# A change to a kernel

A Trainium2 kernel in raw Bass for eight cores. Each change is traced through the code before it is run; then its result is given, and at the end why.

## The inputs

The reference program's inputs, by name, type and shape, before any split over the cores:

~~~text
L0_attn_x: float32 [8, 2048, 1024]
L0_attn_Wq: float32 [1024, 1024]
L0_attn_Wk: float32 [1024, 1024]
L0_attn_Wv: float32 [1024, 1024]
L0_attn_Wo: float32 [1024, 1024]
L0_ffn_cn_w1: float32 [1024, 1024]
L0_ffn_cn_b1: float32 [1024]
L0_ffn_cn_w2: float32 [1024, 512]
L0_ffn_cn_b2: float32 [512]
L0_ffn_cn_w3: float32 [512, 256]
L0_ffn_cn_b3: float32 [256]
L0_ffn_cn_w4: float32 [256, 1]
L0_ffn_cn_b4: float32 [1]
L0_ffn_gc_w1: float32 [1024, 512]
L0_ffn_gc_b1: float32 [512]
L0_ffn_gc_w2: float32 [512, 256]
L0_ffn_gc_b2: float32 [256]
L0_ffn_gc_w3: float32 [256, 1]
L0_ffn_gc_b3: float32 [1]
L0_ffn_adaptive_range: float32 [1]
~~~

## The kernel

This version passes the check below. Parts that the changes do not touch are left out, as marked.

~~~python
import numpy as np
import concourse.bass as bass
import concourse.mybir as mybir
from concourse.bass_utils import run_bass_kernel_spmd
from contextlib import ExitStack
F32 = mybir.dt.float32
F16 = mybir.dt.float16
AF = mybir.ActivationFunctionType
ALU = mybir.AluOpType
AX = mybir.AxisListType
S = 2048
D = 1024
NCH = 8
NTT = 16
NKT = 16
QT = 512
NQT = 4
FT = 256
NF = S // FT
NCY = 3 * NF
NG = NCH * NQT
BATCH = 3
RING = 8
DEN_SCALE = 2048.0
LN_EPS = 1e-5
ATT_EPS = 1e-6
LN_GROUPS = [(0, 2), (2, 4), (4, 8), (8, 12), (12, 16)]
WARM = 32
FILL = [(0, 10), (10, 18), (18, 24)]
QK_AHEAD = 13
QK_FILL = [[2, 1, 3], [2, 1, 3], [0, 0, 0]]
QK_LAST = [[2, 1, 3], [2, 1, 3], [2, 2, 0]]
KV = [1, 5, 10]
def build_nc():
    nc = bass.Bass("TRN2", target_bir_lowering=False)
    x_h = nc.dram_tensor("x", [S, D], F32, kind="ExternalInput")
    wqT = nc.dram_tensor("wqT", [D, D], F32, kind="ExternalInput")
    wkT = nc.dram_tensor("wkT", [D, D], F32, kind="ExternalInput")
    wvT = nc.dram_tensor("wvT", [D, D], F32, kind="ExternalInput")
    woT = nc.dram_tensor("woT", [D, D], F32, kind="ExternalInput")
    w1_h = nc.dram_tensor("w1", [D, D], F32, kind="ExternalInput")
    w2_h = nc.dram_tensor("w2", [D, 512], F32, kind="ExternalInput")
    w3_h = nc.dram_tensor("w3", [512, 256], F32, kind="ExternalInput")
    gw1_h = nc.dram_tensor("gw1", [D, 512], F32, kind="ExternalInput")
    gw2_h = nc.dram_tensor("gw2", [512, 256], F32, kind="ExternalInput")
    ident_s = nc.dram_tensor("ident", [128, 128], F32, kind="ExternalInput")
    bias_s = nc.dram_tensor("bias", [128, 20], F32, kind="ExternalInput")
    sc3_s = nc.dram_tensor("sc3", [1, 3], F32, kind="ExternalInput")
    w4gc_s = nc.dram_tensor("w4gc", [128, 4], F32, kind="ExternalInput")
    out_h = nc.dram_tensor("out", [S, D], F32, kind="ExternalOutput")
    qk_d = nc.dram_tensor("qk_d", [2 * NCH, 128, 2 * S], F16, kind="Internal")
    v_d = nc.dram_tensor("v_d", [S, D], F32, kind="Internal")
    with ExitStack() as ctx:
        def sbt(name, shape, dt=F32):
            return ctx.enter_context(nc.sbuf_tensor(name, shape, dt))
        def sem(name):
            return ctx.enter_context(nc.semaphore(name))
        A = sbt("slotA", [128, 16384])
        B = sbt("slotB", [128, 16384])
        C = sbt("slotC", [128, 16384])
        A16 = A.bitcast(F16)
        B16 = B.bitcast(F16)
        C16 = C.bitcast(F16)
        wblk = [sbt("wblk0", [128, 1024]), sbt("wblk1", [128, 1024])]
        co = sbt("co", [128, 6 * FT])
        ident = sbt("identb", [128, 128])
        bias = sbt("biasb", [128, 20])
        sc3 = sbt("sc3b", [128, 3])
        w4gc = sbt("w4gcb", [128, 4])
        ones16 = sbt("ones16", [128, 64], F16)
        small = sbt("small", [128, 240])
        ps = [ctx.enter_context(nc.psum_tensor(f"sc{i}", [128, 1024], F32)) for i in range(3)]
        acc_b = ctx.enter_context(nc.psum_tensor("accp", [128, 512], F32))
        den_b = ctx.enter_context(nc.psum_tensor("denp", [128, 512], F32))
        bank = [ps[i // 2][:, (i % 2) * 512:(i % 2) * 512 + 512] for i in range(6)]
        bank += [acc_b[:, :], den_b[:, :]]
        acc = [acc_b, den_b]
        th, ka, kb, km, al, be = (co[:, i * FT:(i + 1) * FT] for i in range(6))
        x_in = [sem(f"x_in{r}") for r in range(8)]
        ident_in = sem("ident_in")
        const_in = sem("const_in")
        w1_in = [sem("w1_in0"), sem("w1_in1")]
        w2_in = sem("w2_in")
        w3_in = sem("w3_in")
        gw_in = sem("gw_in")
# ... lines 86 to 93 left out
        out_st = [sem("out_st0"), sem("out_st1")]
        ms_done = sem("ms_done")
        bn_done = sem("bn_done")
        ag_done = sem("ag_done")
# ... lines 98 to 129 left out
        wvh_done = sem("wvh_done")
        wvl_done = sem("wvl_done")
        vprj_done = sem("vprj_done")
        va_done = sem("va_done")
        wbh_done = sem("wbh_done")
        wbl_done = sem("wbl_done")
        prj_done = sem("prj_done")
        qkhi_done = sem("qkhi_done")
        qklo_done = sem("qklo_done")
        wos_done = sem("wos_done")
        sc_done = sem("sc_done")
        sig_done = sem("sig_done")
        av_done = sem("av_done")
        asum_done = sem("asum_done")
        raw_done = sem("raw_done")
        dhi_done = sem("dhi_done")
        dlo_done = sem("dlo_done")
        den_done = sem("den_done")
        rcp_done = sem("rcp_done")
        nrm_done = sem("nrm_done")
        ahi_done = sem("ahi_done")
        alo_done = sem("alo_done")
        wo_done = sem("wo_done")
        res_done = sem("res_done")
        tw_done = sem("tw_done")
        oadd_done = sem("oadd_done")
        block = ctx.enter_context(nc.Block())
        xn_hi = A16[:, 0:16384]
        xn_lo = A16[:, 16384:32768]
        xhv = xn_hi.rearrange("p (c t) -> p c t", c=NCH)
        xlv = xn_lo.rearrange("p (c t) -> p c t", c=NCH)
        wo_hi = A16[:, 0:8192]
        wo_lo = A16[:, 8192:16384]
        xre = [A[:, 8192 + r * 1024: 9216 + r * 1024] for r in range(2)]
        rest = [A[:, 10240 + r * 1024: 11264 + r * 1024] for r in range(2)]
        outt = [A[:, 12288 + r * 1024: 13312 + r * 1024] for r in range(2)]
        asum = [A[:, 14336 + r * 1024: 15360 + r * 1024] for r in range(2)]
        den_hi = co.bitcast(F16)[:, 2048:3072]
        den_lo = A16[:, 22528:23552]
        raw = co[:, 0:512]
        recip = co[:, 512:1024]
        x_sb = [B[:, r * 1024:(r + 1) * 1024] for r in range(8)]
        w1_st = [[B[:, r * 2048 + e * 1024: r * 2048 + (e + 1) * 1024] for e in range(2)] for r in range(2)]
        gw1_sb = B[:, 4096:8192]
        w3_st = B[:, 4096:5120]
        gw2_sb = co[:, 0:1024]
        xnt = [B[:, 8192 + r * 1024: 9216 + r * 1024] for r in range(2)]
        axn = B[:, 10240:11264]
        tmp = axn
        vst = [B[:, 11264 + r * 512: 11776 + r * 512] for r in range(4)]
        w16 = [(B16[:, o:o + 1024], B16[:, o + 1024:o + 2048]) for o in (26624, 28672)]
        qkst = [B16[:, 30720:31744], B16[:, 31744:32768]]
        u_sb = B[:, 0:2048]
        v_uv = B[:, 2048:4096]
# ... lines 184 to 221 left out
        def sums_upto(i):
            return (i // NKT) * 15 + max(i % NKT, 1)
        def batch_of(n):
            return (n * NKT + NKT - 1) // BATCH
        def ln_group(t):
            return [t < hi for _, hi in LN_GROUPS].index(True)
        def x_tile(t):
            return bass.AP(x_h, t * 128 * 1024, [[1024, 128], [1, 1024]])
        def rows(src, kc, n):
            return bass.AP(src, kc * 128 * n, [[n, 128], [1, n]])
        def chunks(src, nk, n):
            return bass.AP(src, 0, [[n, 128], [128 * n, nk], [1, n]])
        def v_cols(i):
            return bass.AP(wvT, (i % 2) * 512 * D + (i // 2) * 512, [[D, 128], [128 * D, 4], [1, 512]])
        def qk_fill(f, c, k):
            tile = QK_FILL if f + 1 < NF else QK_LAST
            flat = tile[0] + tile[1] + tile[2]
            ahead = 2 * QK_AHEAD + 2 + f * sum(QK_FILL[0] + QK_FILL[1] + QK_FILL[2])
            lo = ahead + sum(flat[:3 * c + k])
            return lo, lo + flat[3 * c + k]
        def qk_ends(f, c, gaps):
            lo, hi = qk_fill(f, c, gaps[0])[0], qk_fill(f, c, gaps[-1])[1]
            return range(lo // 2, hi // 2)
        def qk_store(g):
            return bass.AP(qk_d, (g // 4) * 128 * 2 * S + (g % 4) * QT, [[2 * S, 128], [S, 2], [1, QT]])
        def qk_rows(n):
            return bass.AP(qk_d, n * 128 * 2 * S, [[2 * S, 128], [1, 2 * S]])
        def v_pair(pair):
            return bass.AP(v_d, pair * 128, [[D, 128], [128 * D, NKT], [1, 128]])
        def pair_cols(src, pair):
            return bass.AP(src, pair * 128, [[D, 128], [128 * D, 8], [1, 128]])
        def two(a):
            return a.unsqueeze(1).broadcast_to([128, 2, FT])
        def as2(a):
            return a.rearrange("p (c t) -> p c t", c=2)
        @block.sync
        def _(sp):
# ... lines 259 to 299 left out
            def pair_loads(pair):
                r = pair % 2
                sp.dma_start(q_hl[r], qk_rows(2 * pair)).then_inc(qkv_in[r], 16)
                sp.dma_start(k_hl[r], qk_rows(2 * pair + 1)).then_inc(qkv_in[r], 16)
                sp.dma_start(v_sb[r].rearrange("p (t o) -> p t o", t=NKT),
                             v_pair(pair)).then_inc(qkv_in[r], 16)
            for g in range(8 * NCH):
# ... lines 307 to 324 left out
                if g + 1 == qk_fill(NF - 1, 0, 0)[0] // 2:
# ... lines 326 to 331 left out
                    pair_loads(1)
            sp.wait_ge(prj_done, 8 * NCH)
            for kc in range(6):
                if kc >= 2:
                    sp.wait_ge(wos_done, 2 * (kc - 1))
                sp.dma_start(xre[kc % 2], rows(woT, kc, D)).then_inc(wo_in[kc % 2], 16)
            for r in range(2):
                sp.wait_ge(qk_st[r], 16 * 4 * NCH)
            for pair in range(2, NCH):
                sp.wait_ge(sc_done, 64 * (pair - 1))
# ... lines 342 to 364 left out
        def _(pool):
            pool.wait_ge(xnt_done, 2)
            pool.tensor_tensor(axn, xnt[0], xnt[1], ALU.add).then_inc(axn_done, 1)
            for t in range(2, NTT):
                pool.wait_ge(xnt_done, t + 1)
                pool.wait_ge(axn_done, t - 1)
                pool.tensor_tensor(axn, axn, xnt[t % 2], ALU.add).then_inc(axn_done, 1)
        @block.tensor
        def _(pe):
            def transposes(t):
                pe.wait_ge(xnt_done, t + 1)
                if t >= 2:
                    pe.wait_ge(xlo_done, t - 1)
                for c in range(NCH):
                    tp = pe.transpose(ps[t % 2][:, c * 128:(c + 1) * 128],
                                      xnt[t % 2][:, c * 128:(c + 1) * 128], ident[:, :])
                tp.then_inc(xtp_done, 1)
# ... lines 382 to 398 left out
            def queries_keys(lo, hi, f=None):
                for hh in range(lo, hi):
# ... lines 401 to 419 left out
                    if part == 1:
                        mm.then_inc(prj_done, 1)
            def layer1(f, lo, hi):
                for u in range(lo, hi):
# ... lines 424 to 462 left out
            pe.wait_ge(axn_done, 15)
            pe.wait_ge(ms_done, 3)
            pe.wait_ge(va_done, 2 * NTT - 1)
            for c in range(NCH):
# ... lines 467 to 497 left out
            for f in range(NF):
                for c in range(3):
# ... lines 500 to 519 left out
                    queries_keys(*qk_fill(f, c, 0), f)
                    if c == 2 and f + 1 < NF:
                        layer1(f + 1, *FILL[0])
                    for kc in range(4):
# ... lines 524 to 526 left out
                        for oc in range(2):
# ... lines 528 to 532 left out
                            if kc == 3:
                                mm.then_inc(c3_done, 1)
                    if c == 0 and f > 0:
                        pe.wait_ge(kv_done, 10 * f)
                        for h in range(2):
                            hs = slice(h * 128, (h + 1) * 128)
                            pe.matmul(bank[7][:, 2 * h:2 * h + 1], km[0:1, hs], one[0:1, :],
                                      start=True, stop=True)
                            mm = pe.matmul(bank[7][:, 2 * h + 1:2 * h + 2], ka[0:1, hs], one[0:1, :],
                                           start=True, stop=True)
                        mm.then_inc(abt_done, 1)
                    queries_keys(*qk_fill(f, c, 1), f)
                    if c == 2 and f + 1 < NF:
                        layer1(f + 1, *FILL[1])
                    pe.wait_ge(sp_done, 7 * (cy + 1))
# ... lines 548 to 555 left out
                    queries_keys(*qk_fill(f, c, 2), f)
                    if c == 2 and f + 1 < NF:
                        layer1(f + 1, *FILL[2])
            def score_step(i):
                kt, qc, pair = i % NKT, (i // NKT) % NQT, i // 64
                q, k = q_hl[pair % 2], k_hl[pair % 2]
                b = ps[i % 3]
# ... lines 563 to 566 left out
                else:
                    pe.wait_ge(qklo_done, 8 * NCH - 2 + 2 * min(i, 1))
                kh, kl = slice(kt * 128, (kt + 1) * 128), slice(S + kt * 128, S + (kt + 1) * 128)
                qh, ql = slice(qc * QT, (qc + 1) * QT), slice(S + qc * QT, S + (qc + 1) * QT)
                pe.matmul(b[:, 0:512], k[0:64, kh], q[0:64, qh], start=True, stop=False)
                pe.matmul(b[:, 512:1024], k[64:128, kh], q[64:128, qh], start=True, stop=False)
                pe.matmul(b[:, 0:512], k[0:64, kl], q[0:64, qh], start=False, stop=False)
                pe.matmul(b[:, 512:1024], k[64:128, kl], q[64:128, qh], start=False, stop=False)
                pe.matmul(b[:, 0:512], k[0:64, kh], q[0:64, ql], start=False, stop=True)
                pe.matmul(b[:, 512:1024], k[64:128, kh], q[64:128, ql],
                          start=False, stop=True).then_inc(sc_done, 1)
            def value_step(i):
                kt, n, pair = i % NKT, i // NKT, i // 64
                v, w, b = v_sb[pair % 2], sig[i % RING], acc[n % 2]
                pe.wait_ge(sig_done, i + 1)
                if kt == 0 and n == 1:
                    pe.wait_ge(ab_done, NF)
                elif kt == 0 and n > 1:
                    pe.wait_ge(rcp_done, n - 1)
                pe.matmul(b[0:64, :], v[:, kt * 128: kt * 128 + 64], w[:, 0:512],
                          start=(kt == 0), stop=(kt == NKT - 1))
                pe.matmul(b[64:128, :], v[:, kt * 128 + 64: kt * 128 + 128], w[:, 512:1024],
                          start=(kt == 0), stop=(kt == NKT - 1)).then_inc(av_done, 1)
            def denominators(n):
                pe.wait_ge(dlo_done, n + 1)
                pe.wait_ge(raw_done, n + 1)
                b = acc[n % 2]
                pe.matmul(b[0:64, :], ones16[:, :], den_hi[:, 0:512], start=True, stop=False)
                pe.matmul(b[64:128, :], ones16[:, :], den_hi[:, 512:1024], start=True, stop=False)
                pe.matmul(b[0:64, :], ones16[:, :], den_lo[:, 0:512], start=False, stop=True)
                pe.matmul(b[64:128, :], ones16[:, :], den_lo[:, 512:1024],
                          start=False, stop=True).then_inc(den_done, 1)
            steps = NG * NKT
            ended = 0
            for b in range((steps + BATCH - 1) // BATCH + 1):
                for i in range(b * BATCH, min((b + 1) * BATCH, steps)):
                    score_step(i)
                if b == 1:
                    pe.wait_ge(kv_done, 10 * NF)
                    for h in range(2):
                        hs = slice(h * 128, (h + 1) * 128)
                        pe.matmul(bank[7][:, 2 * h:2 * h + 1], km[0:1, hs], one[0:1, :],
                                  start=True, stop=True)
                        mm = pe.matmul(bank[7][:, 2 * h + 1:2 * h + 2], ka[0:1, hs], one[0:1, :],
                                       start=True, stop=True)
                    mm.then_inc(abt_done, 1)
                for i in range(max(b - 1, 0) * BATCH, min(b * BATCH, steps)):
                    value_step(i)
                if ended < NG and b - 1 == batch_of(ended) + 2:
                    denominators(ended)
                    ended += 1
            pe.wait_ge(wos_done, 16)
            pe.wait_ge(sig_done, NG * NKT)
            for t in range(NTT):
                if t == 1:
                    denominators(NG - 1)
                if t >= 3:
                    pe.wait_ge(oadd_done, t - 2)
                pe.wait_ge(alo_done, 29 + t // 4)
                for h in range(2):
                    for kc in range(NCH):
                        o = kc * S + t * 128
                        w = kc * 1024 + h * 512
                        b = bank[2 * (t % 3) + h]
                        pe.matmul(b, at_hi[:, o:o + 128], wo_hi[:, w:w + 512],
                                  start=(kc == 0), stop=False)
                        pe.matmul(b, at_hi[:, o:o + 128], wo_lo[:, w:w + 512],
                                  start=False, stop=False)
                        mm = pe.matmul(b, at_lo[:, o:o + 128], wo_hi[:, w:w + 512],
                                       start=False, stop=(kc == NCH - 1))
                    if h == 1 or t == NTT - 1:
                        mm.then_inc(wo_done, 1)
        @block.vector
        def _(dve):
            dve.memset(ones16[:, :], 1.0 / DEN_SCALE).then_inc(ms_done, 1)
            dve.memset(inv_s, 1.0 / S).then_inc(ms_done, 1)
            dve.memset(one, 1.0).then_inc(ms_done, 1)
            def stats(t):
                g = ln_group(t)
                r = t - LN_GROUPS[g][0]
                dve.wait_ge(x_in[t % 8], 16 * (t // 8 + 1))
                for h in range(2):
                    dve.bn_stats(bnst[:, r * 12 + h * 6: r * 12 + h * 6 + 6],
                                 x_sb[t % 8][:, h * 512:(h + 1) * 512]).then_inc(bn_done, 1)
                dve.wait_ge(bn_done, 2 * (t + 1))
                if g > 0 and r == 0:
                    dve.wait_ge(lnv, 7 * g)
                dve.bn_aggr(mv[:, 2 * r:2 * r + 2], bnst[:, r * 12:(r + 1) * 12]).then_inc(ag_done, 1)
            def scales(g):
                lo, hi = LN_GROUPS[g]
                gs, k = slice(lo, hi), hi - lo
                ve, r0, lt = ve4[:, 0:k], r04[:, 0:k], lt4[:, 0:k]
                dve.wait_ge(ag_done, hi)
                dve.tensor_scalar(ve, mvv[:, 0:k, 1], LN_EPS, None, ALU.add).then_inc(lnv, 1)
                dve.wait_ge(std_done, g + 1)
                dve.reciprocal(r0, std4[:, 0:k]).then_inc(lnv, 1)
                dve.wait_ge(lnv, 7 * g + 2)
                dve.tensor_tensor(lt, r0, r0, ALU.mult).then_inc(lnv, 1)
                dve.wait_ge(lnv, 7 * g + 3)
                dve.tensor_tensor(lt, lt, ve, ALU.mult).then_inc(lnv, 1)
                dve.wait_ge(lnv, 7 * g + 4)
                dve.tensor_scalar(lt, lt, -0.5, 1.5, ALU.mult, ALU.add).then_inc(lnv, 1)
                dve.wait_ge(lnv, 7 * g + 5)
                dve.tensor_tensor(rstd[:, gs], r0, lt, ALU.mult).then_inc(lnv, 1)
                dve.wait_ge(lnv, 7 * g + 6)
                dve.scalar_tensor_tensor(nmr[:, gs], mvv[:, 0:k, 0], -1.0, rstd[:, gs],
                                         ALU.mult, ALU.mult).then_inc(lnv, 1)
            def low_half(t):
                ts_ = slice(t * 128, (t + 1) * 128)
                dve.wait_ge(xhi_done, t + 1)
                dve.tensor_tensor(xlv[:, :, ts_], ps[t % 2].ap().rearrange("p (c t) -> p c t", c=NCH),
                                  xhv[:, :, ts_], ALU.subtract).then_inc(xlo_done, 1)
            def value_weights(i):
                h, ks = i // 4, slice((i % 4) * 1024, (i % 4 + 1) * 1024)
                dve.wait_ge(wvh_done, i + 1)
                dve.tensor_tensor(wv_lo[h][:, ks], wv_st[h][:, ks], wv_hi[h][:, ks],
                                  ALU.subtract).then_inc(wvl_done, 1)
            stats(0)
            stats(1)
            scales(0)
            stats(2)
            stats(3)
            low_half(0)
            scales(1)
            for i in range(4):
                value_weights(i)
            for t in range(4, NTT):
                stats(t)
                if t % 4 == 3:
                    scales(ln_group(t))
                if t > 4:
                    low_half(t - 4)
            for t in range(NTT - 4, NTT):
                low_half(t)
                if t < NTT - 2:
                    value_weights(2 * (t - (NTT - 4)) + 4)
                    value_weights(2 * (t - (NTT - 4)) + 5)
            dve.wait_ge(w2_in, 16)
            dve.wait_ge(wvl_done, 8)
            dve.tensor_copy(w2_hl[0], w2_st).then_inc(w2s_done, 1)
            dve.wait_ge(w2s_done, 1)
            dve.tensor_tensor(w2_hl[1], w2_st, w2_hl[0], ALU.subtract).then_inc(w2s_done, 1)
            def low_weights(n):
                dve.wait_ge(wbh_done, n + 1)
                dve.tensor_tensor(w16[n % 2][1], wblk[n % 2][:, :], w16[n % 2][0],
                                  ALU.subtract).then_inc(wbl_done, 1)
            def low_results(g):
                st = qkst[g % 2]
                dve.wait_ge(qkhi_done, g + 1)
                dve.tensor_tensor(st[:, QT:2 * QT], bank[g % 4], st[:, 0:QT],
                                  ALU.subtract).then_inc(qklo_done, 1)
                if g % 4 == 0 and g // 4 + 1 < 2 * NCH:
                    low_weights(g // 4 + 1)
            def combine(j):
# ... lines 721 to 730 left out
                dve.tensor_copy(m_hi[0][j], wa).then_inc(mspl_done, 1)
                dve.tensor_tensor(tmp, wc, wa, ALU.subtract if first else ALU.add).then_inc(mtmp_done, 1)
                dve.wait_ge(mspl_done, 6 * j + 1)
                dve.tensor_tensor(m_lo[0][j], wa, m_hi[0][j], ALU.subtract).then_inc(mspl_done, 1)
                dve.wait_ge(mspl_done, 6 * j + 2)
                dve.wait_ge(mtmp_done, 2 * j + 1)
                if first:
                    dve.scalar_tensor_tensor(wa, wa, -1.0, wc, ALU.mult,
                                             ALU.subtract).then_inc(mtmp_done, 1)
                else:
                    dve.tensor_tensor(wa, wc, wa, ALU.subtract).then_inc(mtmp_done, 1)
                for m, src in ((1, tmp), (2, wa)):
                    if m == 2:
                        dve.wait_ge(mtmp_done, 2 * j + 2)
                    dve.tensor_copy(m_hi[m][j], src).then_inc(mspl_done, 1)
                    dve.wait_ge(mspl_done, 6 * j + 2 * m + 1)
                    dve.tensor_tensor(m_lo[m][j], src, m_hi[m][j], ALU.subtract).then_inc(mspl_done, 1)
            def net_tables():
                dve.wait_ge(const_in, 48)
                for r in range(4):
                    dve.wait_ge(v_st[r], 16 * 8)
                for kc in range(2):
                    dve.tensor_copy(w3g_rep[:, kc * 128:(kc + 1) * 128],
                                    w4gc[:, 2 + kc:3 + kc].broadcast_to([128, 128])).then_inc(rep_done, 1)
                dve.tensor_scalar(b4h, sc3[:, 0:1], 0.5, None, ALU.mult).then_inc(rep_done, 1)
                dve.tensor_scalar(gb3h, sc3[:, 1:2], 0.5, None, ALU.mult).then_inc(rep_done, 1)
                dve.tensor_scalar(coef_a, sc3[:, 2:3], 0.3, None, ALU.mult).then_inc(rep_done, 1)
                dve.tensor_scalar(coef_t, sc3[:, 2:3], 0.7, None, ALU.mult).then_inc(rep_done, 1)
            def late_weights():
                dve.wait_ge(w3_in, 16)
                dve.tensor_copy(w3_hl[0], w3_st).then_inc(w2s_done, 1)
                dve.wait_ge(w2s_done, 3)
                dve.tensor_tensor(w3_hl[1], w3_st, w3_hl[0], ALU.subtract).then_inc(w2s_done, 1)
                w4 = w4gc[:, 0:2].unsqueeze(2).broadcast_to([128, 2, 128])
                w4h = w4_hl[0].rearrange("p (c o) -> p c o", c=2)
                dve.tensor_copy(w4h, w4).then_inc(w2s_done, 1)
                dve.wait_ge(w2s_done, 5)
                dve.tensor_tensor(w4_hl[1].rearrange("p (c o) -> p c o", c=2), w4, w4h,
                                  ALU.subtract).then_inc(w2s_done, 1)
            def sums(f):
                fs = slice(f * FT, (f + 1) * FT)
# ... lines 772 to 780 left out
                dve.tensor_tensor(t4[:, 2:4, :], xhv[:, 2:4, fs], xhv[:, 6:8, fs],
                                  ALU.subtract).then_inc(s1t_done, 1)
                dve.wait_ge(s1t_done, k + 1)
                dve.tensor_tensor(t4[:, 0:2, :], t4[:, 0:2, :], xlv[:, 0:2, fs],
# ... lines 785 to 792 left out
                dve.tensor_tensor(t4[:, 2:4, :], t4[:, 2:4, :], xlv[:, 6:8, fs],
                                  ALU.subtract).then_inc(s1t_done, 1)
            def sums_split(f):
                dve.wait_ge(s1t_done, 6 * (f + 1))
                if f > 0:
                    dve.wait_ge(a_done, 24 * (f - 1) + 22)
                else:
                    dve.wait_ge(axn_done, 15)
                dve.tensor_copy(s1_hl[0], tmp).then_inc(s1_done, 1)
                dve.wait_ge(s1_done, 2 * f + 1)
                dve.tensor_tensor(s1_hl[1], tmp, s1_hl[0], ALU.subtract).then_inc(s1_done, 1)
            def adds(f, lo, hi):
                for u in range(lo, hi):
# ... lines 806 to 818 left out
            def split(pc, dst, o):
                cy, k = pc // 7, pc % 7
                dve.wait_ge(ge_done, 14 * cy + 2 * (k + 1))
                dve.tensor_tensor(dst[1][:, o:o + 512], gring[pc % 3], dst[0][:, o:o + 512],
                                  ALU.subtract).then_inc(sp_done, 1)
            def mix(f, c, q):
                pc = 7 * (3 * f + c) + q
# ... lines 826 to 833 left out
                if c == 1:
                    dve.tensor_tensor(dst, v, two(ka), ALU.mult).then_inc(mixt_done, 1)
                    dve.wait_ge(mixt_done, n + 1)
                    dve.tensor_tensor(dst, dst, u, ALU.add).then_inc(mix_done, 1)
                else:
# ... lines 839 to 841 left out
                    else:
                        dve.wait_ge(s1_done, 2 * min(f + 2, NF))
                    dve.tensor_tensor(dst, v, two(be), ALU.mult).then_inc(mixt_done, 1)
                    dve.tensor_tensor(part, u, two(al), ALU.mult).then_inc(mixt_done, 1)
                    dve.wait_ge(mixt_done, n + 2)
                    dve.tensor_tensor(dst, dst, part, ALU.add).then_inc(mix_done, 1)
            def couple(f, c):
# ... lines 849 to 857 left out
                elif c == 1:
                    dve.tensor_scalar(kb, th, coef_a, coef_b, ALU.mult,
                                      ALU.add).then_inc(kv_done, 1)
                    dve.wait_ge(kv_done, k + 1)
                    dve.tensor_tensor(km, ka, kb, ALU.mult).then_inc(kv_done, 1)
                    dve.tensor_tensor(be, ka, kb, ALU.add).then_inc(kv_done, 1)
                    dve.wait_ge(kv_done, k + 2)
                    dve.tensor_scalar(al, km, -1.0, 1.0, ALU.mult,
                                      ALU.add).then_inc(kv_done, 1)
                else:
                    dve.tensor_scalar(kb, th, coef_a, coef_b, ALU.mult,
                                      ALU.add).then_inc(kv_done, 1)
                    dve.wait_ge(kv_done, k + 1)
                    dve.tensor_tensor(km, kb, be, ALU.mult).then_inc(kv_done, 1)
                    dve.tensor_tensor(ka, kb, al, ALU.mult).then_inc(kv_done, 1)
                    dve.wait_ge(kv_done, k + 2)
                    dve.tensor_tensor(km, al, km,
                                      ALU.subtract).then_inc(kv_done, 1)
                    dve.wait_ge(kv_done, k + 3)
                    dve.tensor_tensor(ka, be, ka, ALU.add).then_inc(kv_done, 1)
# ... lines 878 to 890 left out
            dve.wait_ge(rep_done, 6)
            dve.tensor_tensor(coef_b, coef_t, thg, ALU.mult).then_inc(gcoef_done, 1)
            dve.wait_ge(gcoef_done, 1)
            dve.tensor_scalar(coef_b, coef_b, 0.1, None, ALU.add).then_inc(gcoef_done, 1)
# ... lines 895 to 937 left out
            def scale_tables():
                dve.wait_ge(ab_done, NF)
                dve.tensor_tensor(s_x, abv[:, :, 0], rstd, ALU.mult).then_inc(fin_done, 1)
                dve.tensor_tensor(s_t, abv[:, :, 1], rstd, ALU.mult).then_inc(fin_done, 1)
                dve.tensor_tensor(b_p, abv[:, :, 0], abv[:, :, 1], ALU.add).then_inc(fin_done, 1)
                dve.tensor_tensor(b_m, abv[:, :, 0], abv[:, :, 1], ALU.subtract).then_inc(fin_done, 1)
                dve.wait_ge(fin_done, 4)
                dve.tensor_scalar(s_x, s_x, 1.0, None, ALU.add).then_inc(fin_done, 1)
                dve.tensor_scalar(s_tn, s_t, -1.0, None, ALU.mult).then_inc(fin_done, 1)
                dve.tensor_tensor(b_p, b_p, nmr, ALU.mult).then_inc(fin_done, 1)
                dve.tensor_tensor(b_m, b_m, nmr, ALU.mult).then_inc(fin_done, 1)
            def split_wo(kc):
                ks = slice(kc * 1024, (kc + 1) * 1024)
                dve.wait_ge(wo_in[kc % 2], 16 * (kc // 2 + 1))
                dve.tensor_copy(wo_hi[:, ks], xre[kc % 2]).then_inc(wos_done, 1)
                dve.wait_ge(wos_done, 2 * kc + 1)
                dve.tensor_tensor(wo_lo[:, ks], xre[kc % 2], wo_hi[:, ks],
                                  ALU.subtract).then_inc(wos_done, 1)
            def normalise(n):
                dve.wait_ge(den_done, n + 1)
                dve.reciprocal(recip, acc[n % 2][:, :]).then_inc(rcp_done, 1)
                dve.wait_ge(rcp_done, n + 1)
                dve.wait_ge(raw_done, n + 1)
                dve.tensor_tensor(recip, raw, recip, ALU.mult).then_inc(nrm_done, 1)
                o = (n // NQT) * S + (n % NQT) * QT
                dve.wait_ge(nrm_done, n + 1)
                dve.tensor_copy(at_hi[:, o:o + QT], recip).then_inc(ahi_done, 1)
                dve.wait_ge(ahi_done, n + 1)
                dve.tensor_tensor(at_lo[:, o:o + QT], recip, at_hi[:, o:o + QT],
                                  ALU.subtract).then_inc(alo_done, 1)
            def low_sums(n):
                dve.wait_ge(dhi_done, n + 1)
                dve.scalar_tensor_tensor(den_lo, asum[n % 2], DEN_SCALE, den_hi,
                                         ALU.mult, ALU.subtract).then_inc(dlo_done, 1)
            dve.wait_ge(prj_done, 8 * NCH)
            for n in range(NG):
                part = asum[n % 2]
                for kt in range(1, NKT):
                    i = n * NKT + kt
                    dve.wait_ge(sig_done, i + 1)
                    if kt == 1:
                        dve.scalar_tensor_tensor(part, sig[(i - 1) % RING], ATT_EPS / 128.0, sig[i % RING],
                                                 ALU.add, ALU.add).then_inc(asum_done, 1)
                    else:
                        dve.wait_ge(asum_done, n * 15 + kt - 1)
                        dve.tensor_tensor(part, part, sig[i % RING], ALU.add).then_inc(asum_done, 1)
                    if kt == 4 and n > 0:
                        low_sums(n - 1)
                    if kt == 10 and n > 0:
                        normalise(n - 1)
                if n == 0:
                    scale_tables()
                if n < 8:
                    split_wo(n)
            low_sums(NG - 1)
            normalise(NG - 1)
            for t in range(NTT):
                r = t % 2
                dve.wait_ge(res_done, 2 * (t + 1))
                for k, (dst, src, s) in enumerate(((0, 2, s_t), (3, 1, s_t), (1, 3, s_tn), (2, 0, s_tn))):
                    dve.scalar_tensor_tensor(rest[r][:, dst * 256:(dst + 1) * 256],
                                             xre[r][:, src * 256:(src + 1) * 256], s[:, t:t + 1],
                                             rest[r][:, dst * 256:(dst + 1) * 256],
                                             ALU.mult, ALU.add).then_inc(tw_done, 1)
                dve.wait_ge(tw_done, 4 * (t + 1))
                dve.wait_ge(wo_done, t + 1)
                if t >= 2:
                    dve.wait_ge(out_st[r], 16 * (t // 2))
                if t + 1 < NTT:
                    dve.tensor_tensor(outt[r], ps[t % 3][:, :], rest[r], ALU.add).then_inc(oadd_done, 1)
# ... lines 1008 to 1014 left out
        def _(act):
            def normal(t):
                act.wait_ge(x_in[t % 8], 16 * (t // 8 + 1))
                act.wait_ge(lnv, 7 * (ln_group(t) + 1))
                if t >= 2:
                    act.wait_ge(xtp_done, t - 1)
                    act.wait_ge(axn_done, max(t - 2, 1))
                act.activation(xnt[t % 2], x_sb[t % 8], AF.Identity, bias=nmr[:, t:t + 1],
                               scale=rstd[:, t:t + 1]).then_inc(xnt_done, 1)
            def high_half(t):
                ts_ = slice(t * 128, (t + 1) * 128)
                act.wait_ge(xtp_done, t + 1)
                act.copy(xhv[:, :, ts_],
                         ps[t % 2].ap().rearrange("p (c t) -> p c t", c=NCH)).then_inc(xhi_done, 1)
            def deviations(g):
                act.wait_ge(lnv, 7 * g + 1)
                k = LN_GROUPS[g][1] - LN_GROUPS[g][0]
                act.activation(std4[:, 0:k], ve4[:, 0:k], AF.Sqrt).then_inc(std_done, 1)
            def value_weights(i):
                h, ks = i // 4, slice((i % 4) * 1024, (i % 4 + 1) * 1024)
                act.wait_ge(wv_in[i // 2], 16)
                act.copy(wv_hi[h][:, ks], wv_st[h][:, ks]).then_inc(wvh_done, 1)
            def values_out(i):
                act.wait_ge(vprj_done, i + 1)
                if i >= 4:
                    act.wait_ge(v_st[i % 4], 16 * (i // 4))
                act.copy(vst[i % 4], bank[4 + i % 4]).then_inc(va_done, 1)
            def high_weights(n):
                act.wait_ge(blk_in[n % 2], 16 * (n // 2 + 1))
                if n >= 2:
                    act.wait_ge(prj_done, 4 * (n - 1))
                act.copy(w16[n % 2][0], wblk[n % 2][:, :]).then_inc(wbh_done, 1)
            def high_results(g):
                act.wait_ge(prj_done, g + 1)
                if g >= 2:
                    act.wait_ge(qk_st[g % 2], 16 * (g // 2))
                act.copy(qkst[g % 2][:, 0:QT], bank[g % 4]).then_inc(qkhi_done, 1)
                if g % 4 == 0 and g // 4 + 1 < 2 * NCH:
                    high_weights(g // 4 + 1)
            act.wait_ge(ms_done, 3)
            act.activation(thg, one, AF.Sqrt)
            deviations(0)
            normal(0)
            normal(1)
            high_half(0)
            deviations(1)
            for i in range(4):
                value_weights(i)
            for t in range(NTT):
                if t + 2 < NTT:
                    if t % 4 == 2:
                        deviations(ln_group(t + 2))
                    normal(t + 2)
                if t + 1 < NTT:
                    high_half(t + 1)
                if t in (10, 11):
                    value_weights(2 * t - 16)
                    value_weights(2 * t - 15)
                values_out(t)
            high_weights(0)
            for t in range(NTT):
                values_out(NTT + t)
            def p1_copies(f, lo, hi):
                for u in range(lo, hi):
                    if u % 3 == 0:
                        k = 8 * f + u // 3
                        act.wait_ge(a_done, 24 * f + u + 1)
                        if k >= 2:
                            act.wait_ge(uv_done, 2 * (k - 1))
                        act.copy(p1sb[k % 2], bank[u % 4][:, 0:FT]).then_inc(p1c_done, 1)
            def gelu_pair(cy, k):
                pc = 7 * cy + k
                f, c = cy // 3, cy % 3
                for e in range(2):
# ... lines 1089 to 1113 left out
                    else:
                        hi, o = g3_hl[0], e * FT
                    if cy > 0 and e == 0:
                        if k < 4:
                            act.wait_ge(c2_done, 4 * cy)
# ... lines 1119 to 1124 left out
            def ab_copy(f):
                act.wait_ge(abt_done, f + 1)
                act.copy(ab[:, 4 * f:4 * f + 4], bank[7][:, 0:4]).then_inc(ab_done, 1)
# ... lines 1128 to 1143 left out
            act.wait_ge(rep_done, 6)
            act.activation(thg, bank[7][:, 0:1], AF.Tanh, bias=gb3h, scale=0.5).then_inc(gact_done, 1)
            p1_copies(0, 0, 24)
            for r in range(4):
# ... lines 1148 to 1151 left out
            for f in range(NF):
                for c in range(3):
# ... lines 1154 to 1157 left out
                    for g in qk_ends(f, c, [0]):
                        high_results(g)
                    if c == 2 and more:
                        p1_copies(f + 1, *FILL[0])
                    gelu_pair(cy, 6)
                    if c == 0 and f > 0:
                        ab_copy(f - 1)
                    if c == 2 and more:
                        p1_copies(f + 1, *FILL[1])
                        for k in range(3):
                            gelu_pair(cy + 1, k)
                    if c == 2 and not more:
                        for g in qk_ends(f, c, [1, 2]):
                            high_results(g)
                    act.wait_ge(c4_done, cy + 1)
                    if cy > 0:
                        act.wait_ge(kv_done, 10 * ((cy - 1) // 3) + KV[(cy - 1) % 3])
                    act.activation(th, bank[6][:, 0:FT], AF.Tanh, bias=b4h, scale=0.5).then_inc(th_done, 1)
                    if c < 2:
                        for k in range(4):
                            gelu_pair(cy + 1, k)
                        for g in qk_ends(f, c, [1, 2]):
                            high_results(g)
                    elif more:
                        p1_copies(f + 1, *FILL[2])
                        gelu_pair(cy + 1, 3)
            def raw_copy(n):
                act.wait_ge(av_done, NKT * (n + 1))
                if n > 0:
                    act.wait_ge(nrm_done, n)
                act.copy(raw, acc[n % 2][:, :]).then_inc(raw_done, 1)
            def high_sums(n):
                act.wait_ge(asum_done, 15 * (n + 1))
                if n > 0:
                    act.wait_ge(den_done, n)
                act.activation(den_hi, asum[n % 2], AF.Identity, scale=DEN_SCALE).then_inc(dhi_done, 1)
            taken = 0
            for i in range(NG * NKT):
                act.wait_ge(sc_done, i + 1)
                if i >= RING:
                    act.wait_ge(av_done, i - RING + 1)
                    act.wait_ge(asum_done, sums_upto(i - RING))
                act.activation(sig[i % RING], ps[i % 3][:, :], AF.Sigmoid, scale=0.125).then_inc(sig_done, 1)
                if i == 2 * BATCH - 1:
                    ab_copy(NF - 1)
                if i % NKT == 5 and i > NKT:
                    high_sums(i // NKT - 1)
                if taken < NG and i == (batch_of(taken) + 2) * BATCH - 1:
                    raw_copy(taken)
                    taken += 1
            high_sums(NG - 1)
            raw_copy(NG - 1)
            act.wait_ge(fin_done, 8)
            for t in range(NTT):
                r = t % 2
                act.wait_ge(xre_in[r], 16 * (t // 2 + 1))
                if t == 1:
                    act.wait_ge(den_done, NG)
                if t >= 2:
                    act.wait_ge(oadd_done, t - 1)
                rv = rest[r].rearrange("p (b n) -> p b n", b=4)
                xv = xre[r].rearrange("p (b n) -> p b n", b=4)
                act.activation(rv[:, 0:4:3, :], xv[:, 0:4:3, :], AF.Identity,
                               bias=b_p[:, t:t + 1], scale=s_x[:, t:t + 1]).then_inc(res_done, 1)
                act.activation(rv[:, 1:3, :], xv[:, 1:3, :], AF.Identity,
                               bias=b_m[:, t:t + 1], scale=s_x[:, t:t + 1]).then_inc(res_done, 1)
    return nc
_NC_CACHE = {}
def _get_nc():
    if "nc" not in _NC_CACHE:
        _NC_CACHE["nc"] = build_nc()
    return _NC_CACHE["nc"]
def _prep_shared(inputs):
    f32 = np.float32
    def g(k):
        return np.asarray(inputs[k], dtype=f32)
    def cols(k, n):
        return np.ascontiguousarray(g(k).reshape(n, 128).T)
# ... lines 1236 to 1254 left out
def kernel(**inputs):
    x = np.asarray(inputs["L0_attn_x"], dtype=np.float32)
    shared = _prep_shared(inputs)
    in_maps = []
    for i in range(8):
        m = dict(shared)
        m["x"] = np.ascontiguousarray(x[i])
        in_maps.append(m)
    nc = _get_nc()
    res = run_bass_kernel_spmd(nc, in_maps, core_ids=list(range(8)))
    return np.stack([np.asarray(res.results[i]["out"]) for i in range(8)], axis=0)
~~~

## The check

Each version is built for the chip and then run in the instruction-level simulator with its race detector on. The run must end, and the outputs must be finite and agree with the reference within bounds. A version can fail by a data race, a semaphore race, a deadlock, NaN or inf, wrong values, a read of memory that it has not written, or a refusal by the build. The simulator fills memory that was never written with NaN and refuses most reads of bytes that still belong to an earlier tile.

## Change 1, to the kernel above

~~~diff
--- before.py
+++ after.py
@@ -21,7 +21,6 @@
 NG = NCH * NQT
 BATCH = 3
 RING = 8
-DEN_SCALE = 2048.0
 LN_EPS = 1e-5
 ATT_EPS = 1e-6
 LN_GROUPS = [(0, 2), (2, 4), (4, 8), (8, 12), (12, 16)]
@@ -67,7 +66,7 @@
         bias = sbt("biasb", [128, 20])
         sc3 = sbt("sc3b", [128, 3])
         w4gc = sbt("w4gcb", [128, 4])
-        ones16 = sbt("ones16", [128, 64], F16)
+        onesk = sbt("onesk", [128, 64])
         small = sbt("small", [128, 240])
         ps = [ctx.enter_context(nc.psum_tensor(f"sc{i}", [128, 1024], F32)) for i in range(3)]
         acc_b = ctx.enter_context(nc.psum_tensor("accp", [128, 512], F32))
@@ -142,8 +141,6 @@
         av_done = sem("av_done")
         asum_done = sem("asum_done")
         raw_done = sem("raw_done")
-        dhi_done = sem("dhi_done")
-        dlo_done = sem("dlo_done")
         den_done = sem("den_done")
         rcp_done = sem("rcp_done")
         nrm_done = sem("nrm_done")
@@ -164,8 +161,6 @@
         rest = [A[:, 10240 + r * 1024: 11264 + r * 1024] for r in range(2)]
         outt = [A[:, 12288 + r * 1024: 13312 + r * 1024] for r in range(2)]
         asum = [A[:, 14336 + r * 1024: 15360 + r * 1024] for r in range(2)]
-        den_hi = co.bitcast(F16)[:, 2048:3072]
-        den_lo = A16[:, 22528:23552]
         raw = co[:, 0:512]
         recip = co[:, 512:1024]
         x_sb = [B[:, r * 1024:(r + 1) * 1024] for r in range(8)]
@@ -588,14 +583,12 @@
                 pe.matmul(b[64:128, :], v[:, kt * 128 + 64: kt * 128 + 128], w[:, 512:1024],
                           start=(kt == 0), stop=(kt == NKT - 1)).then_inc(av_done, 1)
             def denominators(n):
-                pe.wait_ge(dlo_done, n + 1)
+                pe.wait_ge(asum_done, 15 * (n + 1))
                 pe.wait_ge(raw_done, n + 1)
                 b = acc[n % 2]
-                pe.matmul(b[0:64, :], ones16[:, :], den_hi[:, 0:512], start=True, stop=False)
-                pe.matmul(b[64:128, :], ones16[:, :], den_hi[:, 512:1024], start=True, stop=False)
-                pe.matmul(b[0:64, :], ones16[:, :], den_lo[:, 0:512], start=False, stop=True)
-                pe.matmul(b[64:128, :], ones16[:, :], den_lo[:, 512:1024],
-                          start=False, stop=True).then_inc(den_done, 1)
+                pe.matmul(b[0:64, :], onesk[:, :], asum[n % 2][:, 0:512], start=True, stop=True)
+                pe.matmul(b[64:128, :], onesk[:, :], asum[n % 2][:, 512:1024],
+                          start=True, stop=True).then_inc(den_done, 1)
             steps = NG * NKT
             ended = 0
             for b in range((steps + BATCH - 1) // BATCH + 1):
@@ -612,7 +605,7 @@
                     mm.then_inc(abt_done, 1)
                 for i in range(max(b - 1, 0) * BATCH, min(b * BATCH, steps)):
                     value_step(i)
-                if ended < NG and b - 1 == batch_of(ended) + 2:
+                if ended < NG and b - 1 == batch_of(ended) + 1:
                     denominators(ended)
                     ended += 1
             pe.wait_ge(wos_done, 16)
@@ -638,7 +631,7 @@
                         mm.then_inc(wo_done, 1)
         @block.vector
         def _(dve):
-            dve.memset(ones16[:, :], 1.0 / DEN_SCALE).then_inc(ms_done, 1)
+            dve.memset(onesk[:, :], 1.0).then_inc(ms_done, 1)
             dve.memset(inv_s, 1.0 / S).then_inc(ms_done, 1)
             dve.memset(one, 1.0).then_inc(ms_done, 1)
             def stats(t):
@@ -686,15 +679,16 @@
             scales(0)
             stats(2)
             stats(3)
+            scales(1)
             low_half(0)
-            scales(1)
             for i in range(4):
                 value_weights(i)
+            low_half(1)
             for t in range(4, NTT):
                 stats(t)
                 if t % 4 == 3:
                     scales(ln_group(t))
-                if t > 4:
+                if t > 5:
                     low_half(t - 4)
             for t in range(NTT - 4, NTT):
                 low_half(t)
@@ -965,31 +959,25 @@
                 dve.wait_ge(ahi_done, n + 1)
                 dve.tensor_tensor(at_lo[:, o:o + QT], recip, at_hi[:, o:o + QT],
                                   ALU.subtract).then_inc(alo_done, 1)
-            def low_sums(n):
-                dve.wait_ge(dhi_done, n + 1)
-                dve.scalar_tensor_tensor(den_lo, asum[n % 2], DEN_SCALE, den_hi,
-                                         ALU.mult, ALU.subtract).then_inc(dlo_done, 1)
-            dve.wait_ge(prj_done, 8 * NCH)
             for n in range(NG):
                 part = asum[n % 2]
                 for kt in range(1, NKT):
                     i = n * NKT + kt
                     dve.wait_ge(sig_done, i + 1)
                     if kt == 1:
+                        if n > 1:
+                            dve.wait_ge(den_done, n - 1)
                         dve.scalar_tensor_tensor(part, sig[(i - 1) % RING], ATT_EPS / 128.0, sig[i % RING],
                                                  ALU.add, ALU.add).then_inc(asum_done, 1)
                     else:
                         dve.wait_ge(asum_done, n * 15 + kt - 1)
                         dve.tensor_tensor(part, part, sig[i % RING], ALU.add).then_inc(asum_done, 1)
                     if kt == 4 and n > 0:
-                        low_sums(n - 1)
-                    if kt == 10 and n > 0:
                         normalise(n - 1)
                 if n == 0:
                     scale_tables()
                 if n < 8:
                     split_wo(n)
-            low_sums(NG - 1)
             normalise(NG - 1)
             for t in range(NTT):
                 r = t % 2
@@ -1056,8 +1044,8 @@
             deviations(0)
             normal(0)
             normal(1)
+            deviations(1)
             high_half(0)
-            deviations(1)
             for i in range(4):
                 value_weights(i)
             for t in range(NTT):
@@ -1186,11 +1174,6 @@
                 if n > 0:
                     act.wait_ge(nrm_done, n)
                 act.copy(raw, acc[n % 2][:, :]).then_inc(raw_done, 1)
-            def high_sums(n):
-                act.wait_ge(asum_done, 15 * (n + 1))
-                if n > 0:
-                    act.wait_ge(den_done, n)
-                act.activation(den_hi, asum[n % 2], AF.Identity, scale=DEN_SCALE).then_inc(dhi_done, 1)
             taken = 0
             for i in range(NG * NKT):
                 act.wait_ge(sc_done, i + 1)
@@ -1200,19 +1183,14 @@
                 act.activation(sig[i % RING], ps[i % 3][:, :], AF.Sigmoid, scale=0.125).then_inc(sig_done, 1)
                 if i == 2 * BATCH - 1:
                     ab_copy(NF - 1)
-                if i % NKT == 5 and i > NKT:
-                    high_sums(i // NKT - 1)
                 if taken < NG and i == (batch_of(taken) + 2) * BATCH - 1:
                     raw_copy(taken)
                     taken += 1
-            high_sums(NG - 1)
             raw_copy(NG - 1)
             act.wait_ge(fin_done, 8)
             for t in range(NTT):
                 r = t % 2
                 act.wait_ge(xre_in[r], 16 * (t // 2 + 1))
-                if t == 1:
-                    act.wait_ge(den_done, NG)
                 if t >= 2:
                     act.wait_ge(oadd_done, t - 1)
                 rv = rest[r].rearrange("p (b n) -> p b n", b=4)
~~~

### Trace

1. The hunks in order.
 - `DEN_SCALE` goes.
 - `ones16` (F16, 128 B per partition) becomes `onesk` (F32, 256 B).
 - Semaphores `dhi_done` and `dlo_done` go, with the views `den_hi` (co columns 1024:1536) and `den_lo` (A columns 11264:11776).
 - `denominators` waits on `asum_done` and `raw_done`, and does two fp32 matmuls from `asum`. It is called one batch earlier.
 - The memset becomes 1.0 on `onesk`.
 - DVE start: `scales(1)` moves before `low_half(0)`, and `low_half(1)` moves before the t loop.
 - DVE attention: `low_sums` and the `prj_done` wait go, a `den_done` wait is added at kt 1, and `normalise` moves from kt 10 to kt 4.
 - ACT: `deviations(1)` moves before `high_half(0)`; `high_sums` and the t==1 `den_done` wait go.

2. Space. Printed tensors per partition: A, B and C 196608, wblk 8192, co 6144, ident 512, bias 80, sc3 12, w4gc 16, onesk 256, small 960. The sum is 212780 B. The Trainium skill's SBUF page gives 224 KiB less 16 KiB of scratch, about 208 KiB, so next to nothing remains. Rounding the small ones up to 32 B gives 212832, which fits. Lines 86 to 129 and 184 to 221 are partly left out, so an unseen allocation there cannot be counted.

3. Operands of the new matmuls. The stationary operand is `onesk` [128,64] F32; the moving operand is `asum[n % 2][:, 0:512]`, F32 with 512 columns; each output is one 2 KiB bank, partitions 0:64 and then 64:128. Both operands start at partition 0 and share a dtype. Each matmul has `start=True`, and the two touch different quadrants, so by the Trainium skill's PSUM page neither clears the other's bits. `onesk` is written by the first memset with `ms_done`, and PE passes `pe.wait_ge(ms_done, 3)` long before. Legal and initialised.

4. Value of the denominator. Before: (2048·asum split in two) times 1/2048. Now: asum times 1.0 in fp32. Both give the sum over 128 partitions, and ATT_EPS/128 still adds up to ATT_EPS. The result is the same to rounding.

5. Can the earlier call of `denominators` deadlock? n=0: `batch_of(0)` = 15//3 = 5, so the call falls at b=7, after scores 21..23 and values 18..20. `raw_copy(0)` stands on ACT after sigmoid 20, since (5+2)·3−1 = 20. Sigmoid 20 needs score 20 (issued at b=6), `av_done` 13 and `asum_done` 12. `raw_copy(0)` needs `av_done` 16, and value 15 was issued at b=6. Score 23 reuses the bank of score 20, whose sigmoid precedes the copy; the exact wait in `score_step` is left out. `asum_done` 15 comes from i=15. No cycle.

6. n=1 and n=2. `batch_of(1)` = 10: raw copy after i=35, call at b=12, where scores 36..38 precede it. DVE blocks in `normalise(1)` after its add of i=36; score 36 is already issued, and sigmoid 36 needs only `asum_done` 27 and `av_done` 29. `raw_copy(1)` needs `nrm_done` 1, which comes from `normalise(0)` after i=20. n=2: raw copy after i=50, call at b=17, `normalise(2)` after i=52, whose score is also issued at b=17. The three residues of 16n+15 mod 3 are thereby covered.

7. Last trips. `batch_of(30)` = 165: raw copy at i=500, call at b=167. `batch_of(31)` = 170 would call at b=172, but the loop ends at b=171, so `ended` stays 31 and the printed `denominators(NG - 1)` at t==1 makes the 32nd. ACT's in-loop copy for 31 would be at i=515, beyond 511, so the printed tail copy does it. PE's t=0 needs `alo_done` 29; t=1 issues the denominators before anything needs `oadd_done`. DVE's `normalise(31)` then gets `den_done` 32, and PE's t=3 waits for `oadd_done` 1, which follows it. Exactly once each, without a cycle.

8. Is `asum` overwritten while PE reads it? At n=2, kt 1 writes `asum[0]`, read by `denominators(0)`. The added `dve.wait_ge(den_done, n - 1)` demands 1, the completion of that group's last matmul. At n=31 it demands 30, group 29, the same parity. The final read of `asum[1]` has no later writer. Closed by that line.

9. PSUM banks. `denominators(n)` overwrites `acc[n % 2]` after `raw_done` n+1, so ACT has finished reading. The reciprocal waits for `den_done` n+1. Values of n+2 wait `rcp_done` n+1; for n+2=2, value 32 waits for 1. Values of n+1, running meanwhile, use the other bank. Writer and readers are ordered.

10. `raw` and `recip` in co. `raw_copy(n)` waits `nrm_done` n, the last reader of `raw`. The first copy overwrites `th` and `ka`; PE's last read of `ka` is at b==1, before value 15, and `av_done` 16 comes after it. The skill says matmuls complete in order. `recip` overwrites kb/km only after `den_done` 1.

11. The removed `prj_done` wait on DVE. `asum` lies at A columns 14336:16384, that is xn_lo chunks 6 and 7, which the projections read. Can the first add land early? It waits `sig_done` 2, hence `sc_done` 2. The fill counts give 28 + 7·12 + 16 = 128 halves, so all 64 groups precede the first score in PE order. Moreover score 1 waits `qklo_done` 64, behind `qkhi_done` 64, behind ACT's `act.wait_ge(prj_done, g + 1)`. The wait was redundant, also for `split_wo`'s writes.

12. The removed t==1 wait on ACT. `rest[1]` is A 11264:12288, which overlapped `den_lo`. Now no printed access remains there besides the tail, and old projection reads are over. `denominators(31)` reads A 15360:16384, clear of `rest` and `outt`. Nothing needs the wait.

13. LayerNorm reorder. DVE `scales(1)` raises `lnv` to 8 and waits `std_done` 2; ACT's `deviations(1)` waits `lnv` 8, right behind `normal(0)` and `normal(1)`, which need `lnv` 7. Then ACT does `high_half(0)` and four value weights, and DVE follows in the matching order. `low_half(1)` waits `xhi_done` 2: ACT does `normal(2)` first (`lnv` 14 already reached, `axn_done` 1 from Pool), then `high_half(1)`, all before `values_out(0)`. No cycle forms.

14. Does each low half still run once, in order? 0, 1, then t=6..15 gives 2..11, then 12..15. `scales(2)` at t=7 still follows low halves 0..2, so ACT can reach `deviations(2)` through `values_out(1)`. PE's `values` is left out, but its supply of `xlo_done` only arrives earlier. The std4/ve4 handoffs still go through `lnv` and `std_done`.

15. Weighing. No fault is found. The riskiest new access is PE reading `asum` directly while DVE reuses it, closed by `dve.wait_ge(den_done, n - 1)` and `pe.wait_ge(asum_done, 15 * (n + 1))`. The narrow SBUF margin and the left-out lines remain as doubts. The forecast is a pass.

Verdict before the run: it passes the check (chance of passing: 87 in 100).

### Result

The version passed the check. It also gave the right result on a Trainium2 chip.

## Why change 1 passed

A near version deadlocked:

~~~text
DeadlockException: Deadlock detected!
simulate(): machine quiescent with 5 timeline(s) still parked — deadlock:
  Core 0: ACT waits for DVE, DVE waits for ACT.
  Core 0: ACT is stuck at I-19054 (EventSemaphore, just before kernel.py:1020): lnv (Sem139) is 14 and must be >= 15. DVE I-15368 (TensorScalarPtr, kernel.py:653) would add 1, but comes 8 instructions after I-15360, where DVE is stuck; 20 more instructions would add to it.
[cut]
~~~

From that version to this one:

~~~diff
--- before.py
+++ after.py
@@ -689,11 +689,11 @@
                 if t % 4 == 3:
                     scales(ln_group(t))
-                if t > 4:
-                    low_half(t - 3)
-            for i in range(4, 8):
-                if i % 2 == 0:
-                    low_half(NTT - 5 + i // 2)
-                value_weights(i)
-            low_half(NTT - 1)
+                if t > 5:
+                    low_half(t - 4)
+            for t in range(NTT - 4, NTT):
+                low_half(t)
+                if t < NTT - 2:
+                    value_weights(2 * (t - (NTT - 4)) + 4)
+                    value_weights(2 * (t - (NTT - 4)) + 5)
             dve.wait_ge(w2_in, 16)
             dve.wait_ge(wvl_done, 8)
~~~

The order of `low_half` and `scales` on DVE against `high_half` and `deviations` on ACT could most easily have broken. Both queues run in program order, and a wait holds everything behind it.

ACT runs `high_half(2)` at its t=1 and `deviations(2)` at t=2, before `high_half(3)`. So only low halves 0 to 2 may stand before `scales(2)`, which DVE issues at t=7. `if t > 5:` with `low_half(t - 4)` keeps this: t=6 gives 2, which waits for `xhi_done` 3. The same holds later: low half 6 before `scales(3)`, 10 before `scales(4)`.

The near version ran `low_half(t - 3)`, so t=6 gave 3 and waited for `xhi_done` 4. That count lies behind `deviations(2)`, whose `act.wait_ge(lnv, 7 * g + 1)` is the message's 15; `lnv` stands at 14. DVE's blocked wait is not named, but counting fits: from the wait in `low_half(3)` to the first add of `scales(2)` is 8 instructions, I-15360 to I-15368. All groups raise `lnv` to 35, so 20 more follow, as printed. The rule comes from the code's order and the message.

The new direct reads of `asum` are held by `dve.wait_ge(den_done, n - 1)`; `normalise(n - 2)`, which DVE runs at kt 4 of the trip before, already waits for the same count, so the added line repeats it.

The trace in hindsight. The forecast was right. Step 14 decided the point that the near version breaks: "`scales(2)` at t=7 still follows low halves 0..2". It named `deviations(2)` but tested group 2 only and did not put `xhi_done` 3 against `high_half(2)`; groups 3 and 4 close in the same way. Step 15 ranked the `asum` reuse as riskiest, which step 8 closes.

One clause of step 14 is false: that the supply of `xlo_done` "only arrives earlier". `low_half(1)` moved forward, but `low_half(0)` now stands after `scales(1)`, so the first count comes later in DVE's order. This is harmless, because `scales(1)` needs only `deviations(1)`, which ACT now runs before `high_half(0)` and which waits for nothing from PE. 

Steps 5, 11 and 14 leaned on unprinted lines of `score_step` and `values`, and step 2 on unseen allocations. The pass settles that the SBUF total fits and that the unprinted waits form no cycle; the right result on the chip agrees.

To carry over. When work is moved between two in-order queues that wait on each other, list for each group which item of the other queue is needed by every wait ahead of the group's add, and check that this item precedes the other queue's own wait for that add. Test every group, as a shift by one item closes the cycle.
